# A change to a kernel

A Trainium2 kernel in Tile. Each change is traced through the code before it is run; then its result is given, and at the end why.

## The inputs

From the reference program:

~~~python
kernel_name = 'mk_cond_resid_d2_seqx_r8_66e575'
~~~

The reference program's inputs, by name, type and shape:

~~~text
x: float32 [8, 128, 512]
itok_B_0_15: int32 [8]
itok_Bx16_0_63: int32 [8, 16]
itok_B_207_1644: int32 [8]
L0_cond_weight: float32 [16, 512, 512]
L1_cond_Wq: float32 [4096, 512]
L1_cond_Wk: float32 [1024, 512]
L1_cond_Wv: float32 [1024, 512]
L1_cond_Wo: float32 [512, 4096]
L1_cond_q_norm_w: float32 [128]
L1_cond_k_norm_w: float32 [128]
L1_cond_k_cache: float32 [64, 32, 8, 128]
L1_cond_v_cache: float32 [64, 32, 8, 128]
~~~

## The kernel

This version passes the check below. Lines that stand in the diff are not repeated here, as marked.

~~~python
import math
from contextlib import ExitStack
import numpy as np
import concourse.bass as bass
import concourse.tile as tile
from concourse import mybir
from concourse.masks import make_identity
from concourse._compat import with_exitstack
FP = mybir.dt.float32
I32 = mybir.dt.int32
AF = mybir.ActivationFunctionType
ALU = mybir.AluOpType
AX = mybir.AxisListType
PSUM = bass.MemoryType.PSUM
P = 128
B = 8
S = 128
HID = 512
KC = HID // P
D = 128
HQ, HK = 32, 8
REP = HQ // HK
PAGES, PSIZE, NPP = 64, 32, 16
# ... lines 24 to 29 stand in the diff
GQ = HQ // G
THETA = 10000.0
EPS = 1e-6
SCALE = 1.0 / float(np.sqrt(D))
NEG = -1e30
TWO_PI_1 = 6.28125
TWO_PI_2 = math.floor((2 * math.pi - TWO_PI_1) * 2**20) / 2**20
TWO_PI_3 = 2 * math.pi - TWO_PI_1 - TWO_PI_2
ROUND = 1.5 * 2**23
PI_BELOW = 3.1415925
@with_exitstack
def lora_then_paged_attention(
    ctx: ExitStack,
    tc: tile.TileContext,
    x: bass.AP,
    adapter_ids: bass.AP,
    block_table: bass.AP,
    seqlens: bass.AP,
    lora_w: bass.AP,
    wq: bass.AP,
    wk: bass.AP,
    wv: bass.AP,
    wo: bass.AP,
    q_norm_w: bass.AP,
    k_norm_w: bass.AP,
    k_cache: bass.AP,
    v_cache: bass.AP,
    inv_freq: bass.AP,
# ... lines 58 to 220 stand in the diff
            nc.vector.scalar_tensor_tensor(
# ... lines 222 to 310 stand in the diff
                t[:, :, hi : hi + H2],
                SW[:, table, b, lo : lo + H2].unsqueeze(1).to_broadcast([P, heads, H2]),
                ALU.mult,
# ... lines 314 to 449 stand in the diff
    "itok_Bx16_0_63",
    "itok_B_207_1644",
    "L0_cond_weight",
    "L1_cond_Wq",
    "L1_cond_Wk",
    "L1_cond_Wv",
    "L1_cond_Wo",
    "L1_cond_q_norm_w",
    "L1_cond_k_norm_w",
    "L1_cond_k_cache",
    "L1_cond_v_cache",
]
_OUT = ((B, S, HID), "float32")
def _inv_freq():
    e = np.arange(0, D, 2, dtype=np.float32) / np.float32(D)
    power = np.power(THETA, e.astype(np.float64)).astype(np.float32)
    return np.float32(1.0) / power
def kernel(**inputs):
    import concourse.bacc as bacc
    from concourse.bass_utils import run_bass_kernel_spmd
    nc = bacc.Bacc("TRN2", target_bir_lowering=False, num_devices=1)
    arrays = {f"in_{name}_dram": np.ascontiguousarray(inputs[name]) for name in _INS}
    arrays["in_inv_freq_dram"] = _inv_freq()
    args = [
        nc.dram_tensor(name, a.shape, mybir.dt.from_np(a.dtype), kind="ExternalInput").ap()
        for name, a in arrays.items()
    ]
    shape, dtype = _OUT
    args.append(
        nc.dram_tensor("out_0_dram", shape, mybir.dt.from_np(np.dtype(dtype)), kind="ExternalOutput").ap()
    )
    with tile.TileContext(nc) as tc:
        lora_then_paged_attention(tc, *args)
    r = run_bass_kernel_spmd(nc, [arrays], core_ids=[0])
    return r.results[0]["out_0_dram"]
~~~

## The check

Each version is built for the chip and then run in the instruction-level simulator with its race detector on. The run must end, and the outputs must be finite and agree with the reference within bounds. A version can fail by a data race, a semaphore race, a deadlock, NaN or inf, wrong values, a read of memory that it has not written, or a refusal by the build. The simulator fills memory that was never written with NaN and refuses most reads of bytes that still belong to an earlier tile. Tile gives a tile its slot at its first write; tiles of one tag take their slots in the order in which the code first writes them, while other ready work may be reordered; a deadlock over slots is found when the kernel is built.

## Change 1, to the kernel above

~~~diff
--- before.py
+++ after.py
@@ -24,6 +24,9 @@
 L = NPP * PSIZE
 LC = L // P
 LA = L + S
+Q4 = P // 4
+NC = LA // P
+QK = LA // 4
 NADAPT = 16
 G = 4
 GK = HK // G
@@ -58,163 +61,213 @@
     out: bass.AP,
 ):
     nc = tc.nc
-    const = ctx.enter_context(tc.tile_pool(name="const", bufs=1))
-    wts = ctx.enter_context(tc.tile_pool(name="wts", bufs=1))
-    stage = ctx.enter_context(tc.tile_pool(name="stage", bufs=3))
-    ps_sc = ctx.enter_context(tc.tile_pool(name="ps_sc", bufs=2, space=PSUM))
-    ps_tr = ctx.enter_context(tc.tile_pool(name="ps_tr", bufs=2, space=PSUM))
-    ps_mm = ctx.enter_context(tc.tile_pool(name="ps_mm", bufs=2, space=PSUM))
+    H2 = D // 2
+    GW = GK * D
+    def pool(name, bufs=1, **kw):
+        return ctx.enter_context(tc.tile_pool(name=name, bufs=bufs, **kw))
+    const = pool("const")
+    wts = pool("wts")
+    stage = pool("stage", 6)
+    lora = pool("lora")
+    cache = pool("cache")
+    values_p = pool("values", 2)
+    work = pool("work")
+    probs = pool("probs", 3)
+    turned = pool("turned", 2)
+    pts = pool("pts", 2)
+    small = pool("small", 2)
+    xch = pool("xch", 3, space=bass.MemoryType.DRAM)
+    ps_sc = pool("ps_sc", 2, space=PSUM)
+    ps_tr = pool("ps_tr", 2, space=PSUM)
+    ps_mm = pool("ps_mm", 2, space=PSUM)
+    ctx.enter_context(tc.manual_schedule())
+    ids_i = const.tile([P, B], I32, name="ids_i")
+    nc.sync.dma_start(out=ids_i, in_=adapter_ids.partition_broadcast(P))
+    acc = [const.tile([P, HID], FP, name=f"acc_{b}") for b in range(B)]
+    x1T = [const.tile([P, KC, S], FP, name=f"x1T_{b}") for b in range(B)]
+    def load_x(b, eng=None):
+        (eng or nc.sync).dma_start(out=acc[b], in_=x[b])
+    load_x(0, nc.scalar)
+    par = const.tile([P, 1], I32, name="par")
+    nc.gpsimd.iota(par, pattern=[[0, 1]], base=0, channel_multiplier=1)
     ident = const.tile([P, P], FP, name="ident")
     make_identity(nc, ident)
-    ids_i = const.tile([P, B], I32, name="ids_i")
-    nc.sync.dma_start(out=ids_i, in_=adapter_ids.partition_broadcast(P))
+    lora_ix = const.tile([P, HID // P, B], I32, name="lora_ix")
+    for t in range(HID // P):
+        nc.vector.scalar_tensor_tensor(
+            out=lora_ix[:, t, :],
+            in0=ids_i,
+            scalar=float(HID),
+            in1=par.to_broadcast([P, B]),
+            op0=ALU.mult,
+            op1=ALU.add,
+        )
+        if t:
+            nc.vector.tensor_scalar(
+                lora_ix[:, t, :], lora_ix[:, t, :], float(t * P), None, ALU.add
+            )
+    lora_rows = lora_w.rearrange("m o i -> (m o) i")
+    def weight_rows(kind, g, n):
+        if kind == "kv":
+            src = wk if n < 2 else wv
+            lo = g * GW + (n % 2) * P
+            return src[lo : lo + P, :]
+        if kind in ("q0", "q1"):
+            lo = (g * GQ + 4 * int(kind[1])) * D + n * P
+            return wq[lo : lo + P, :]
+        half = int(kind[1])
+        lo = (g * GQ + 4 * half) * D
+        return wo[n * P : (n + 1) * P, lo : lo + 4 * D]
+    def load_raw(dst, key):
+        kind, a, n = key
+        if kind == "lora":
+            nc.gpsimd.indirect_dma_start(
+                out=dst,
+                out_offset=None,
+                in_=lora_rows,
+                in_offset=bass.IndirectOffsetOnAxis(ap=lora_ix[:, n, a : a + 1], axis=0),
+            )
+        else:
+            nc.sync.dma_start(out=dst, in_=weight_rows(kind, a, n))
+    raw = {}
+    first = {}
+    for kind, pl, tag in (("kv", turned, "tp"), ("lora", turned, "tp"), ("q0", pts, "pT"), ("q1", pts, "pT")):
+        t = pl.tile([P, 4, REP, QK], FP, tag=tag, name=f"raw_{kind}")
+        first[kind] = t.rearrange("p a r k -> p (a r k)")
+    for n in range(4):
+        raw["lora", 0, n] = first["lora"][:, n * 512 : (n + 1) * 512]
+        load_raw(raw["lora", 0, n], ("lora", 0, n))
+    for kind in ("kv", "q0", "q1"):
+        for n in range(4):
+            raw[kind, 0, n] = first[kind][:, n * 512 : (n + 1) * 512]
+    steps = [(g, b) for g in range(G) for b in range(B)]
+    last = len(steps) - 1
+    TR = 0.11
+    turns_at = {}
+    def at(i, s, early, f, n=4, key=None):
+        turns_at.setdefault((i + s // 8, s % 8), []).append((early, n * TR, f, key))
+    def weights_at(i, s, early, *key):
+        at(i, s, early, lambda: turn_weights(key), key=key)
+    for i, (g, b) in enumerate(steps):
+        at(i, 0, True, lambda i=i: turn_q(i, 1))
+        at(i, 1, True, lambda i=i: turn_kc(i, 1))
+        at(i, 2, True, lambda i=i: turn_k(i, 1), 1)
+        if i < last:
+            at(i, 5, True, lambda i=i: turn_q(i + 1, 0))
+            at(i, 6, True, lambda i=i: turn_kc(i + 1, 0))
+            at(i, 6, False, lambda i=i: turn_k(i + 1, 0), 1)
+        if g == 0 and b + 2 < B:
+            at(i, 0, True, lambda b=b: turn_x(b + 2))
+            for n in range(4):
+                weights_at(i, 1 + n, False, "lora", b + 2, n)
+            at(i, 7, False, lambda b=b: turn_x1(b + 2))
+        if b == 0:
+            lo = 0 if i == 0 else 8
+            for n in range(4):
+                weights_at(i, lo + n // 2, False, "o0", g, n)
+            for n in range(4):
+                weights_at(i, lo + 2 + n // 2, False, "o1", g, n)
+        if b == B - 2 and g + 1 < G:
+            for k, kind in enumerate(("kv", "q0", "q1")):
+                for n in range(4):
+                    weights_at(i, 3 + 2 * k + n // 2, False, kind, g + 1, n)
+    ring = [("lora", 1, n) for n in range(4)]
+    for when in sorted(turns_at):
+        turns_at[when].sort(key=lambda t: not t[0])
+        ring += [t[3] for t in turns_at[when] if t[3]]
+    ring_at = [0]
+    used, loads_due = [0], [0]
+    def load_next():
+        if ring_at[0] < len(ring):
+            key = ring[ring_at[0]]
+            ring_at[0] += 1
+            t = stage.tile([P, 512], FP, tag="st", name="st_{}_{}_{}".format(*key))
+            load_raw(t, key)
+            raw[key] = t
+    for n in range(4):
+        load_raw(raw["kv", 0, n], ("kv", 0, n))
+    wn = const.tile([P, 2, D], FP, name="wn")
+    nc.scalar.dma_start(out=wn[:, 0, :], in_=q_norm_w.partition_broadcast(P))
+    nc.scalar.dma_start(out=wn[:, 1, :], in_=k_norm_w.partition_broadcast(P))
+    ivf = const.tile([P, H2], FP, name="ivf")
+    nc.scalar.dma_start(out=ivf, in_=inv_freq.partition_broadcast(P))
+    len_i = const.tile([P, B], I32, name="len_i")
+    nc.sync.dma_start(out=len_i, in_=seqlens.partition_broadcast(P))
     bt_i = const.tile([P, B * LC, 4], I32, name="bt_i")
     nc.sync.dma_start(
         out=bt_i.rearrange("p c q -> p (c q)"),
         in_=block_table.rearrange("b n -> (b n)").partition_broadcast(P),
     )
-    len_i = const.tile([P, B], I32, name="len_i")
-    nc.sync.dma_start(out=len_i, in_=seqlens.partition_broadcast(P))
-    acc = const.tile([P, B, HID], FP, name="acc")
-    for b in range(B):
-        nc.sync.dma_start(out=acc[:, b, :], in_=x[b])
-    wn = const.tile([P, 2, D], FP, name="wn")
-    nc.scalar.dma_start(out=wn[:, 0, :], in_=q_norm_w.partition_broadcast(P))
-    nc.scalar.dma_start(out=wn[:, 1, :], in_=k_norm_w.partition_broadcast(P))
-    ivf = const.tile([P, D // 2], FP, name="ivf")
-    nc.scalar.dma_start(out=ivf, in_=inv_freq.partition_broadcast(P))
-    par = const.tile([P, 1], I32, name="par")
-    nc.gpsimd.iota(par, pattern=[[0, 1]], base=0, channel_multiplier=1)
-    lora_ix = const.tile([P, B], I32, name="lora_ix")
-    nc.vector.scalar_tensor_tensor(
-        out=lora_ix,
-        in0=ids_i,
-        scalar=float(HID // 4),
-        in1=par.to_broadcast([P, B]),
-        op0=ALU.mult,
-        op1=ALU.add,
-    )
+    for n in range(4):
+        load_raw(raw["q0", 0, n], ("q0", 0, n))
+    load_x(1)
+    for n in range(4):
+        load_raw(raw["q1", 0, n], ("q1", 0, n))
+    load_x(2)
     slot = const.tile([P, 1], I32, name="slot")
     for r in range(4):
         nc.gpsimd.iota(
             slot[32 * r : 32 * r + 32, :], pattern=[[0, 1]], base=0, channel_multiplier=G
         )
     row_ix = const.tile([P, G, B * LC], I32, name="row_ix")
-    for r in range(4):
-        rows = slice(32 * r, 32 * r + 32)
-        nc.vector.scalar_tensor_tensor(
-            out=row_ix[rows, 0, :],
-            in0=bt_i[rows, :, r],
-            scalar=float(PSIZE * G),
-            in1=slot[rows, :].to_broadcast([32, B * LC]),
-            op0=ALU.mult,
-            op1=ALU.add,
-        )
-    for g in range(1, G):
-        nc.vector.tensor_scalar(row_ix[:, g, :], row_ix[:, 0, :], float(g), None, ALU.add)
-    flip = [0]
-    def evacuate(dst, src):
-        flip[0] += 1
-        if flip[0] % 3 == 0:
-            nc.vector.tensor_copy(dst, src)
-        else:
-            nc.scalar.copy(dst, src)
-    def transposed(dst, blocks, name):
-        t = ps_tr.tile([P, 4, P], FP, tag="tr", name=name)
-        n = len(blocks)
-        for j, blk in enumerate(blocks):
-            nc.tensor.transpose(t[:, j, :], blk, ident)
-        evacuate(dst, t[:, :n, :])
-    wqT = [None]
-    wkvT = [None]
-    woT = [None]
-    def prepare_qkv(g):
-        wqT[0] = wts.tile([P, KC, GQ * D], FP, tag="wqT", name=f"wqT_{g}")
-        wkvT[0] = wts.tile([P, KC, 2 * GK * D], FP, tag="wkvT", name=f"wkvT_{g}")
-        rows_q, rows_k = GQ * D, GK * D
-        pieces = [(wq[g * rows_q + r : g * rows_q + r + 256], wqT[0], r) for r in range(0, rows_q, 256)]
-        pieces.append((wk[g * rows_k : (g + 1) * rows_k], wkvT[0], 0))
-        pieces.append((wv[g * rows_k : (g + 1) * rows_k], wkvT[0], rows_k))
-        for n, (src, dst, at) in enumerate(pieces):
-            st = stage.tile([P, 2, HID], FP, tag="st", name=f"st_{g}_{n}")
-            nc.sync.dma_start(out=st, in_=src.rearrange("(t p) k -> p t k", p=P))
-            for t in range(2):
-                transposed(
-                    dst[:, :, at + t * P : at + (t + 1) * P],
-                    [st[:, t, c * P : (c + 1) * P] for c in range(KC)],
-                    f"wt_{g}_{n}_{t}",
-                )
-    def prepare_o(g):
-        woT[0] = wts.tile([P, GQ, HID], FP, tag="woT", name=f"woT_{g}")
-        for t in range(HID // P):
-            st = stage.tile([P, GQ, D], FP, tag="st", name=f"sto_{g}_{t}")
-            nc.sync.dma_start(
-                out=st.rearrange("p h d -> p (h d)"),
-                in_=wo[t * P : (t + 1) * P, g * GQ * D : (g + 1) * GQ * D],
-            )
-            for h in range(0, GQ, 4):
-                transposed(
-                    woT[0][:, h : h + 4, t * P : (t + 1) * P],
-                    [st[:, h + j, :] for j in range(4)],
-                    f"wot_{g}_{t}_{h}",
-                )
-    x1T = const.tile([P, KC, B * S], FP, name="x1T")
-    lora_rows = lora_w.rearrange("m (p j) i -> (m p) (j i)", j=4)
-    with tc.tile_pool(name="lora", bufs=2) as lora:
-        raw = {}
-        def gather_lora(b):
-            raw[b] = lora.tile([P, 4 * HID], FP, tag="wr", name=f"wr_{b}")
-            nc.gpsimd.indirect_dma_start(
-                out=raw[b],
-                out_offset=None,
-                in_=lora_rows,
-                in_offset=bass.IndirectOffsetOnAxis(ap=lora_ix[:, b : b + 1], axis=0),
-            )
-        gather_lora(0)
-        gather_lora(1)
-        prepare_qkv(0)
-        for b in range(B):
-            xT = lora.tile([P, KC, S], FP, tag="xT", name=f"xT_{b}")
-            transposed(xT, [acc[:, b, c * P : (c + 1) * P] for c in range(KC)], f"x_{b}")
-            wr = raw[b].rearrange("p (j i) -> p j i", j=4)
-            wT = lora.tile([P, KC, HID], FP, tag="wT", name=f"wT_{b}")
-            for c in range(KC):
-                transposed(
-                    wT[:, c, :].rearrange("k (p j) -> k j p", j=4),
-                    [wr[:, j, c * P : (c + 1) * P] for j in range(4)],
-                    f"lw_{b}_{c}",
-                )
-            if b + 2 < B:
-                gather_lora(b + 2)
-            y = ps_mm.tile([P, HID], FP, tag="mm", name=f"y_{b}")
-            for c in range(KC):
-                nc.tensor.matmul(
-                    y, lhsT=xT[:, c, :], rhs=wT[:, c, :], start=(c == 0), stop=(c == KC - 1)
-                )
-            nc.vector.tensor_tensor(acc[:, b, :], y, acc[:, b, :], ALU.add)
-            transposed(
-                x1T[:, :, b * S : (b + 1) * S],
-                [acc[:, b, c * P : (c + 1) * P] for c in range(KC)],
-                f"x1_{b}",
-            )
-    H2 = D // 2
+    val_ix = const.tile([P, G, B, NC], I32, name="val_ix")
+    nc.gpsimd.memset(val_ix[96:128, 0, :, :], 0)
+    bt_v = bt_i.rearrange("p (b r) q -> p b (r q)", b=B)
+    def row_numbers():
+        for r in range(4):
+            rows = slice(32 * r, 32 * r + 32)
+            nc.vector.scalar_tensor_tensor(
+                out=row_ix[rows, 0, :],
+                in0=bt_i[rows, :, r],
+                scalar=float(PSIZE * G),
+                in1=slot[rows, :].to_broadcast([32, B * LC]),
+                op0=ALU.mult,
+                op1=ALU.add,
+            )
+        for a in range(4):
+            rows = slice(Q4 * a, Q4 * a + Q4)
+            n = min(NC, NPP - NC * a)
+            nc.vector.scalar_tensor_tensor(
+                out=val_ix[rows, 0, :, 0:n],
+                in0=bt_v[rows, :, NC * a : NC * a + n],
+                scalar=float(PSIZE * G),
+                in1=slot[rows, :].unsqueeze(2).to_broadcast([Q4, B, n]),
+                op0=ALU.mult,
+                op1=ALU.add,
+            )
+        for g in range(1, G):
+            nc.vector.tensor_scalar(row_ix[:, g, :], row_ix[:, 0, :], float(g), None, ALU.add)
+            nc.vector.tensor_scalar(
+                val_ix[:, g, :, :], val_ix[:, 0, :, :], float(g), None, ALU.add
+            )
     CW = const.tile([P, 2, B, D], FP, name="CW")
     SW = const.tile([P, 2, B, D], FP, name="SW")
     len_f = const.tile([P, B], FP, name="len_f")
-    nc.vector.tensor_copy(len_f, len_i)
-    with tc.tile_pool(name="rope", bufs=1) as rp:
-        par_f = rp.tile([P, 1], FP, name="par_f")
+    key_no = const.tile([P, L], FP, name="key_no")
+    nc.gpsimd.iota(
+        key_no, pattern=[[1, L]], base=0, channel_multiplier=0, allow_small_or_imprecise_dtypes=True
+    )
+    mhalf = const.tile([P, GQ + GK], FP, name="mhalf")
+    nc.gpsimd.memset(mhalf, -0.5)
+    masks = [const.tile([P, LA], FP, name=f"mask_{n}") for n in range(2)]
+    for m in masks:
+        nc.gpsimd.memset(m[:, L:LA], 0.0)
+    def rope_tables():
+        nc.vector.tensor_copy(len_f, len_i)
+        par_f = const.tile([P, 1], FP, name="par_f")
         nc.vector.tensor_copy(par_f, par)
-        pos = rp.tile([P, B], FP, name="pos")
+        pos = const.tile([P, B], FP, name="pos")
         nc.vector.tensor_scalar(pos, len_f, par_f, None, ALU.add)
-        ang = rp.tile([P, B, H2], FP, name="ang")
+        def temp(tag):
+            t = work.tile([P, 4, D], FP, tag=tag, name=f"rope_{tag}")
+            return t.rearrange("p h (u d) -> p (h u) d", u=2)
+        ang, turns, sin, cos = temp("q0"), temp("q1"), temp("sq"), temp("sw")
         nc.vector.tensor_tensor(
             ang,
             pos.unsqueeze(2).to_broadcast([P, B, H2]),
             ivf.unsqueeze(1).to_broadcast([P, B, H2]),
             ALU.mult,
         )
-        turns = rp.tile([P, B, H2], FP, name="turns")
         nc.vector.tensor_scalar(turns, ang, 1.0 / (2 * math.pi), ROUND, ALU.mult, ALU.add)
         nc.vector.tensor_scalar(turns, turns, ROUND, None, ALU.subtract)
         for part in (TWO_PI_1, TWO_PI_2, TWO_PI_3):
@@ -222,89 +275,124 @@
                 out=ang, in0=turns, scalar=-part, in1=ang, op0=ALU.mult, op1=ALU.add
             )
         nc.vector.tensor_scalar(ang, ang, PI_BELOW, -PI_BELOW, ALU.min, ALU.max)
-        sin = rp.tile([P, B, H2], FP, name="sin")
         nc.scalar.activation(sin, ang, AF.Sin)
-        cos = rp.tile([P, B, H2], FP, name="cos")
         nc.scalar.activation(cos, ang, AF.Abs)
         nc.vector.tensor_scalar(cos, cos, -1.0, math.pi / 2, ALU.mult, ALU.add)
         nc.scalar.activation(cos, cos, AF.Sin)
-        for n in range(2):
+        for n in (1, 0):
             w1 = wn[:, n, 0:H2].unsqueeze(1).to_broadcast([P, B, H2])
             w2 = wn[:, n, H2:D].unsqueeze(1).to_broadcast([P, B, H2])
-            nc.vector.tensor_tensor(CW[:, n, :, 0:H2], cos, w1, ALU.mult)
-            nc.vector.tensor_tensor(CW[:, n, :, H2:D], cos, w2, ALU.mult)
+            nc.gpsimd.tensor_tensor(CW[:, n, :, 0:H2], cos, w1, ALU.mult)
+            nc.gpsimd.tensor_tensor(CW[:, n, :, H2:D], cos, w2, ALU.mult)
             nc.vector.tensor_tensor(SW[:, n, :, H2:D], sin, w1, ALU.mult)
             nc.vector.tensor_tensor(SW[:, n, :, 0:H2], sin, w2, ALU.mult)
             nc.vector.tensor_scalar(SW[:, n, :, 0:H2], SW[:, n, :, 0:H2], -1.0, None, ALU.mult)
-    key_no = const.tile([P, L], FP, name="key_no")
-    nc.gpsimd.iota(
-        key_no, pattern=[[1, L]], base=0, channel_multiplier=0, allow_small_or_imprecise_dtypes=True
-    )
-    mhalf = const.tile([P, GQ + GK], FP, name="mhalf")
-    nc.vector.memset(mhalf, -0.5)
-    cache = ctx.enter_context(tc.tile_pool(name="cache", bufs=2))
-    work = ctx.enter_context(tc.tile_pool(name="work", bufs=2))
-    probs = ctx.enter_context(tc.tile_pool(name="probs", bufs=2 * REP))
-    pts = ctx.enter_context(tc.tile_pool(name="pts", bufs=4))
-    small = ctx.enter_context(tc.tile_pool(name="small", bufs=4))
-    steps = [(g, b) for g in range(G) for b in range(B)]
+    pending = []
+    UNIT = 0.86
+    def transposed(name, blocks, dsts, copy=None):
+        t = ps_tr.tile([P, 4, P], FP, tag="tr", name=name)
+        for j, blk in enumerate(blocks):
+            nc.tensor.transpose(t[:, j, :], blk, ident)
+        for dst, lo, n in dsts:
+            (copy or nc.scalar.copy)(dst, t[:, lo : lo + n, :])
+    def chunks(ap):
+        return [ap[:, c * P : (c + 1) * P] for c in range(KC)]
+    wT = {}
+    def turn_weights(key, copy=None):
+        kind, a, n = key
+        used[0] += 1
+        if n == 0:
+            if kind == "lora":
+                wT[kind] = lora.tile([P, KC, HID], FP, tag="wT", name=f"wT_{a}")
+            else:
+                wT[kind] = wts.tile([P, 4, 512], FP, tag=kind, name=f"w_{kind}_{a}")
+        transposed(
+            "wt_{}_{}_{}".format(*key),
+            chunks(raw.pop(key)),
+            [(wT[kind][:, :, n * P : (n + 1) * P], 0, 4)],
+            copy,
+        )
+    def turn_x(b, copy=None):
+        xT[b] = lora.tile([P, KC, S], FP, tag="xT", name=f"xT_{b}")
+        transposed(f"x_{b}", chunks(acc[b]), [(xT[b], 0, 4)], copy)
+    def turn_x1(b, copy=None):
+        transposed(f"x1_{b}", chunks(acc[b]), [(x1T[b], 0, 4)], copy)
+    xT = {}
+    def group(name, pieces, after):
+        y = [None]
+        def piece(k, operands):
+            if k == 0:
+                if len(pending) > 1:
+                    run(pending)
+                y[0] = ps_mm.tile([P, HID], FP, tag="mm", name=name)
+            lhsT, rhs = operands()
+            nc.tensor.matmul(y[0], lhsT=lhsT, rhs=rhs, start=(k == 0), stop=(k == len(pieces) - 1))
+            if k == len(pieces) - 1:
+                after(y[0])
+        return [(UNIT, lambda k=k, o=o: piece(k, o)) for k, o in enumerate(pieces)]
+    def add_to_acc(b, store=False):
+        def after(y):
+            def add():
+                nc.vector.tensor_tensor(acc[b], y, acc[b], ALU.add)
+                if store:
+                    nc.sync.dma_start(out=out[b], in_=acc[b])
+            pending.append(add)
+        return after
+    def lora_y(b):
+        return group(
+            f"y_{b}",
+            [lambda c=c: (xT[b][:, c, :], wT["lora"][:, c, :]) for c in range(KC)],
+            add_to_acc(b),
+        )
     k_rows = k_cache.rearrange("n s (g h) d -> (n s g) (h d)", g=G)
     v_rows = v_cache.rearrange("n s (g h) d -> (n s g) (h d)", g=G)
-    GW = GK * D
     class Step:
-        pass
+        def __init__(self):
+            self.kT, self.qT, self.q, self.pT, self.oT = {}, {}, {}, {}, {}
+            self.qs, self.nqs = {}, {}
     st = [Step() for _ in steps]
-    def gather(i):
+    def gather_k(i, c):
         g, b = steps[i]
         s = st[i]
-        s.kc = cache.tile([P, LC, GW], FP, tag="kc", name=f"kc_{i}")
-        s.vc = cache.tile([P, LC, GW], FP, tag="vc", name=f"vc_{i}")
-        for dst, src in ((s.kc, k_rows), (s.vc, v_rows)):
-            for c in range(LC):
-                at = b * LC + c
-                nc.gpsimd.indirect_dma_start(
-                    out=dst[:, c, :],
-                    out_offset=None,
-                    in_=src,
-                    in_offset=bass.IndirectOffsetOnAxis(ap=row_ix[:, g, at : at + 1], axis=0),
-                )
-        s.mask = work.tile([P, LA], FP, tag="mask", name=f"mask_{i}")
-        nc.gpsimd.memset(s.mask[:, L:LA], 0.0)
+        if c == 0:
+            s.kc = cache.tile([P, LC, GW], FP, tag="kc", name=f"kc_{i}")
+        at = b * LC + c
+        nc.gpsimd.indirect_dma_start(
+            out=s.kc[:, c, :],
+            out_offset=None,
+            in_=k_rows,
+            in_offset=bass.IndirectOffsetOnAxis(ap=row_ix[:, g, at : at + 1], axis=0),
+        )
+    def gather_v(i, c):
+        g, b = steps[i]
+        s = st[i]
+        if c == 0:
+            s.vc = values_p.tile([P, NC, GW], FP, tag="vc", name=f"vc_{i}")
+        rows = P if c == 0 else 3 * Q4
+        nc.gpsimd.indirect_dma_start(
+            out=s.vc[0:rows, c, :],
+            out_offset=None,
+            in_=v_rows,
+            in_offset=bass.IndirectOffsetOnAxis(ap=val_ix[0:rows, g, b, c : c + 1], axis=0),
+        )
+    def place_v(i):
+        s = st[i]
+        for t in range(4):
+            nc.sync.dma_start(out=s.vc[3 * Q4 : P, 1 + t, :], in_=s.v[Q4 * t : Q4 * t + Q4, :])
+    def make_mask(i):
+        b = steps[i][1]
         nc.vector.tensor_scalar(
-            s.mask[:, 0:L], key_no, len_f[:, b : b + 1], NEG, ALU.is_ge, ALU.mult
-        )
-    def project(i, n):
-        g, b = steps[i]
-        s = st[i]
-        if n == 0:
-            s.q = work.tile([P, GQ, D], FP, tag="q", name=f"q_{i}")
-            s.k = work.tile([P, GK, D], FP, tag="k", name=f"k_{i}")
-            s.v = work.tile([P, GW], FP, tag="v", name=f"v_{i}")
-            s.ss = small.tile([P, GQ + GK], FP, tag="ss", name=f"ss_{i}")
-        y = ps_mm.tile([P, HID], FP, tag="mm", name=f"pj_{i}_{n}")
-        w, at = (wqT[0], n * 512) if n < 2 else (wkvT[0], 0)
-        for c in range(KC):
-            nc.tensor.matmul(
-                y,
-                lhsT=x1T[:, c, b * S : (b + 1) * S],
-                rhs=w[:, c, at : at + 512],
-                start=(c == 0),
-                stop=(c == KC - 1),
-            )
-        if n < 2:
-            heads, dst, table = 4, s.q[:, 4 * n : 4 * n + 4, :], 0
-            ss = s.ss[:, 4 * n : 4 * n + 4]
-        else:
-            heads, dst, table = GK, s.k, 1
-            ss = s.ss[:, GQ : GQ + GK]
-            nc.scalar.copy(s.v, y[:, GW : 2 * GW])
+            masks[i % 2][:, 0:L], key_no, len_f[:, b : b + 1], NEG, ALU.is_ge, ALU.mult
+        )
+    def rotate(i, y, dst, ss, table, heads):
+        b = steps[i][1]
         t = y[:, 0 : heads * D].rearrange("p (h d) -> p h d", d=D)
-        sq = work.tile([P, 4, D], FP, tag="sq", name=f"sq_{i}_{n}")
+        sq = work.tile([P, 4, D], FP, tag="sq", name=f"sq_{i}_{table}")
         nc.scalar.activation(sq[:, 0:heads, :], t, AF.Square)
         nc.vector.tensor_tensor(
             dst, t, CW[:, table, b, :].unsqueeze(1).to_broadcast([P, heads, D]), ALU.mult
         )
-        sw = work.tile([P, 4, D], FP, tag="sw", name=f"sw_{i}_{n}")
+        sw = work.tile([P, 4, D], FP, tag="sw", name=f"sw_{i}_{table}")
         for lo, hi in ((0, H2), (H2, 0)):
             nc.vector.tensor_tensor(
                 sw[:, 0:heads, lo : lo + H2],
@@ -314,136 +402,275 @@
             )
         nc.gpsimd.tensor_tensor(dst, dst, sw[:, 0:heads, :], ALU.add)
         nc.vector.tensor_reduce(ss, sq[:, 0:heads, :], AX.X, ALU.add)
-        if n == 2:
-            s.rs = small.tile([P, GQ + GK], FP, tag="rs", name=f"rs_{i}")
-            nc.vector.tensor_scalar(s.ss, s.ss, 1.0 / D, EPS, ALU.mult, ALU.add)
-            nc.gpsimd.tensor_tensor(s.rs, s.ss, mhalf, ALU.pow)
-            s.qs = small.tile([P, GQ], FP, tag="qs", name=f"qs_{i}")
-            s.nqs = small.tile([P, GQ], FP, tag="nqs", name=f"nqs_{i}")
-            nc.vector.tensor_scalar(s.qs, s.rs[:, 0:GQ], SCALE, None, ALU.mult)
-            nc.vector.tensor_scalar(s.nqs, s.rs[:, 0:GQ], -SCALE, None, ALU.mult)
-            for j in range(GK):
-                nc.vector.tensor_scalar(
-                    s.k[:, j, :], s.k[:, j, :], s.rs[:, GQ + j : GQ + j + 1], None, ALU.mult
+    def norm_scales(i, n, width):
+        s = st[i]
+        ss = s.ss[n]
+        rs = small.tile([P, 6], FP, tag=f"rs{n}", name=f"rs_{i}_{n}")
+        nc.vector.tensor_scalar(ss[:, 0:width], ss[:, 0:width], 1.0 / D, EPS, ALU.mult, ALU.add)
+        nc.gpsimd.tensor_tensor(rs[:, 0:width], ss[:, 0:width], mhalf[:, 0:width], ALU.pow)
+        def rest():
+            s.qs[n] = small.tile([P, 4], FP, tag=f"qs{n}", name=f"qs_{i}_{n}")
+            s.nqs[n] = small.tile([P, 4], FP, tag=f"nqs{n}", name=f"nqs_{i}_{n}")
+            nc.vector.tensor_scalar(s.qs[n], rs[:, 0:4], SCALE, None, ALU.mult)
+            nc.vector.tensor_scalar(s.nqs[n], rs[:, 0:4], -SCALE, None, ALU.mult)
+            if n == 0:
+                for j in range(GK):
+                    nc.vector.tensor_scalar(
+                        s.k[:, j, :], s.k[:, j, :], rs[:, 4 + j : 5 + j], None, ALU.mult
+                    )
+        pending.append(rest)
+    def project(i, what):
+        g, b = steps[i]
+        s = st[i]
+        def after_kv(y):
+            s.k = work.tile([P, GK, D], FP, tag="k", name=f"k_{i}")
+            s.v = work.tile([P, GW], FP, tag="v", name=f"v_{i}")
+            s.ss = [
+                small.tile([P, 6], FP, tag=f"ss{n}", name=f"ss_{i}_{n}") for n in range(2)
+            ]
+            def rest():
+                nc.scalar.copy(s.v, y[:, GW : 2 * GW])
+                rotate(i, y, s.k, s.ss[0][:, 4:6], 1, GK)
+            pending.append(rest)
+        def after_q(n):
+            def after(y):
+                s.q[n] = work.tile([P, 4, D], FP, tag=f"q{n}", name=f"q_{i}_{n}")
+                def rest():
+                    rotate(i, y, s.q[n], s.ss[n][:, 0:4], 0, 4)
+                    norm_scales(i, n, 6 if n == 0 else 4)
+                pending.append(rest)
+            return after
+        after = after_kv if what == "kv" else after_q(int(what[1]))
+        return group(
+            f"pj_{i}_{what}",
+            [lambda c=c: (x1T[b][:, c, :], wT[what][:, c, :]) for c in range(KC)],
+            after,
+        )
+    def turn_kc(i, j, copy=None):
+        s = st[i]
+        s.kT[j] = work.tile([P, LA], FP, tag=f"kT{j}", name=f"kT_{i}_{j}")
+        transposed(
+            f"kct_{i}_{j}",
+            [s.kc[:, c, j * D : (j + 1) * D] for c in range(LC)],
+            [(s.kT[j][:, 0:L].rearrange("d (c p) -> d c p", p=P), 0, LC)],
+            copy,
+        )
+    def turn_k(i, j, copy=None):
+        s = st[i]
+        transposed(
+            f"kt_{i}_{j}",
+            [s.k[:, j, :]],
+            [(s.kT[j][:, L:LA].rearrange("d (c p) -> d c p", p=P), 0, 1)],
+            copy,
+        )
+    def turn_q(i, n, copy=None):
+        s = st[i]
+        s.qT[n] = work.tile([P, 4, S], FP, tag=f"qT{n}", name=f"qT_{i}_{n}")
+        transposed(f"qt_{i}_{n}", [s.q[n][:, h, :] for h in range(4)], [(s.qT[n], 0, 4)], copy)
+    def values(i, j):
+        s = st[i]
+        def operands(c):
+            pT = s.pT[j].rearrange("p b r (c q) -> p c (b r) q", c=NC)
+            return s.vc[:, c, j * D : (j + 1) * D], pT[:, c, :, :]
+        def after(o):
+            s.oT[j] = work.tile([P, REP, S], FP, tag=f"oT{j}", name=f"oT_{i}_{j}")
+            def copy():
+                nc.scalar.copy(
+                    s.oT[j].rearrange("p r (b q) -> p r b q", b=4),
+                    o.rearrange("p (b r q) -> p r b q", b=4, r=REP),
                 )
-    def transpose_step(i):
-        s = st[i]
-        s.kT = work.tile([P, GK, LA], FP, tag="kT", name=f"kT_{i}")
-        s.qT = work.tile([P, GQ, S], FP, tag="qT", name=f"qT_{i}")
-        for j in range(GK):
-            transposed(
-                s.kT[:, j, 0:L].rearrange("d (c p) -> d c p", p=P),
-                [s.kc[:, c, j * D : (j + 1) * D] for c in range(LC)],
-                f"kct_{i}_{j}",
-            )
-        for h in range(0, GQ, 4):
-            transposed(s.qT[:, h : h + 4, :], [s.q[:, h + j, :] for j in range(4)], f"qt_{i}_{h}")
-        transposed(s.kT[:, :, L:LA], [s.k[:, j, :] for j in range(GK)], f"kt_{i}")
-    def scores(i, j, fill=()):
-        s = st[i]
-        fill = list(fill)
-        mx = small.tile([P, REP], FP, tag="mx", name=f"mx_{i}_{j}")
-        nb = small.tile([P, REP], FP, tag="nb", name=f"nb_{i}_{j}")
-        sm = small.tile([P, REP], FP, tag="sm", name=f"sm_{i}_{j}")
-        rc = small.tile([P, REP], FP, tag="rc", name=f"rc_{i}_{j}")
-        pr = []
-        for r in range(REP):
-            h = j * REP + r
+            pending.append(copy)
+        return group(f"o_{i}_{j}", [lambda c=c: operands(c) for c in range(NC)], after)
+    def output(i):
+        g, b = steps[i]
+        s = st[i]
+        return group(
+            f"out_{i}",
+            [
+                lambda h=h: (s.oT[h // 4][:, h % 4, :], wT[f"o{h // 4}"][:, h % 4, :])
+                for h in range(GQ)
+            ],
+            add_to_acc(b, g == G - 1),
+        )
+    class Unit:
+        pass
+    def turn_p(u, r):
+        if r == 0:
+            u.tp = turned.tile([P, 4, REP, QK], FP, tag="tp", name=f"tp_{u.i}_{u.j}")
+        nc.vector.transpose(u.tp[:, :, r, :], u.p.pop(r).rearrange("q (a k) -> q a k", a=4))
+    def send(u):
+        u.scr = xch.tile([4, Q4, 4, REP * QK], FP, tag="xp", name=f"xp_{u.i}_{u.j}")
+        for b in range(4):
+            nc.sync.dma_start(
+                out=u.scr[:, :, b, :].rearrange("a i x -> i a x"),
+                in_=u.tp[Q4 * b : Q4 * b + Q4].rearrange("i a r k -> i a (r k)"),
+            )
+    def receive(u):
+        pT = pts.tile([P, 4, REP, QK], FP, tag="pT", name=f"pT_{u.i}_{u.j}")
+        nc.sync.dma_start(
+            out=pT.rearrange("p b r k -> p (b r k)"),
+            in_=u.scr.rearrange("a i b x -> (a i) (b x)"),
+        )
+        st[u.i].pT[u.j] = pT
+    def run(queue):
+        calls = list(queue)
+        queue.clear()
+        for f in calls:
+            f()
+    both = [0]
+    def either(dst, src):
+        both[0] += 1
+        if both[0] % 2:
+            nc.scalar.copy(dst, src)
+        else:
+            nc.vector.tensor_copy(dst, src)
+    def flush(pieces=()):
+        for _, f in pieces:
+            f()
+        while pending:
+            run(pending)
+    turn_x(0, nc.scalar.copy)
+    for n in range(4):
+        turn_weights(("kv", 0, n), nc.scalar.copy)
+    row_numbers()
+    for n in range(4):
+        turn_weights(("lora", 0, n), either)
+    for _ in range(6):
+        load_next()
+    for c in range(LC):
+        gather_k(0, c)
+    for c in range(NC):
+        gather_v(0, c)
+    for _, f in lora_y(0):
+        f()
+    for n in range(4):
+        turn_weights(("q0", 0, n), nc.scalar.copy)
+    flush()
+    turn_x1(0, nc.scalar.copy)
+    turn_x(1, nc.scalar.copy)
+    rope_tables()
+    pj = project(0, "kv")
+    flush(pj)
+    for n in range(4):
+        turn_weights(("q1", 0, n), nc.scalar.copy)
+    flush(project(0, "q0"))
+    for n in range(4):
+        turn_weights(("lora", 1, n), either)
+        load_next()
+    for _, f in lora_y(1):
+        f()
+    turn_kc(0, 0, nc.scalar.copy)
+    flush()
+    turn_x1(1, nc.scalar.copy)
+    turn_q(0, 0, nc.scalar.copy)
+    turn_k(0, 0, nc.scalar.copy)
+    flush(project(0, "q1"))
+    used[0] = 0
+    make_mask(0)
+    place_v(0)
+    prev = None
+    to_read = []
+    for i, (g, b) in enumerate(steps):
+        s = st[i]
+        main = []
+        if i:
+            main += values(i - 1, 0)
+        if i < last:
+            main += project(i + 1, "kv") + project(i + 1, "q0")
+        if g == 0 and b + 2 < B:
+            main += lora_y(b + 2)
+        if i:
+            main += values(i - 1, 1)
+        if i < last:
+            main += project(i + 1, "q1")
+        if i:
+            main += output(i - 1)
+        unit = None
+        for h in range(8):
+            j, r = h // 4, h % 4
+            if r == 0:
+                unit = Unit()
+                unit.i, unit.j, unit.p = i, j, {}
+                unit.mx, unit.nb, unit.sm, unit.rc = (
+                    small.tile([P, REP], FP, tag=t, name=f"{t}_{i}_{j}")
+                    for t in ("mx", "nb", "sm", "rc")
+                )
             sc = ps_sc.tile([P, 1024], FP, tag="sc", name=f"sc_{i}_{h}")
             for lo, hi in ((0, L), (L, LA)):
                 nc.tensor.matmul(
-                    sc[:, lo:hi], lhsT=s.qT[:, h, :], rhs=s.kT[:, j, lo:hi], start=True, stop=True
+                    sc[:, lo:hi], lhsT=s.qT[j][:, r, :], rhs=s.kT[j][:, lo:hi], start=True, stop=True
                 )
             p = probs.tile([P, LA], FP, tag="p", name=f"p_{i}_{h}")
+            unit.p[r] = p
+            one = slice(r, r + 1)
             nc.vector.tensor_tensor_reduce(
                 out=p,
                 in0=sc[:, 0:LA],
-                in1=s.mask,
+                in1=masks[i % 2],
                 scale=1.0,
                 scalar=-3.0e38,
                 op0=ALU.add,
                 op1=ALU.max,
-                accum_out=mx[:, r : r + 1],
-            )
-            nc.vector.tensor_tensor(
-                nb[:, r : r + 1], mx[:, r : r + 1], s.nqs[:, h : h + 1], ALU.mult
-            )
+                accum_out=unit.mx[:, one],
+            )
+            nc.vector.tensor_tensor(unit.nb[:, one], unit.mx[:, one], s.nqs[j][:, one], ALU.mult)
+            run(pending)
+            turns = turns_at.pop((i, h), [])
+            for early, _, f, _ in turns:
+                if early:
+                    f()
             nc.scalar.activation(
-                p,
-                p,
-                AF.Exp,
-                bias=nb[:, r : r + 1],
-                scale=s.qs[:, h : h + 1],
-                accum_out=sm[:, r : r + 1],
-            )
-            nc.vector.reciprocal(rc[:, r : r + 1], sm[:, r : r + 1])
-            nc.gpsimd.tensor_scalar(p, p, rc[:, r : r + 1], 1.0, ALU.mult, ALU.mult)
-            pr.append(p)
-            if fill:
-                fill.pop(0)()
-        for f in fill:
+                p, p, AF.Exp, bias=unit.nb[:, one], scale=s.qs[j][:, one], accum_out=unit.sm[:, one]
+            )
+            if prev is not None:
+                u, pr = prev
+                turn_p(u, pr)
+                if pr == REP - 1:
+                    send(u)
+                    to_read.append((8 * i + h, u))
+            while to_read and to_read[0][0] < 8 * i + h:
+                receive(to_read.pop(0)[1])
+            ahead = sum(c for k in range(h + 1, 8) for _, c, _, _ in turns_at.get((i, k), []))
+            mine = sum(t[1] for t in turns)
+            share = (sum(c for c, _ in main) + ahead + mine) / (8 - h) - mine
+            took = 0.0
+            while main and (h == 7 or took + main[0][0] / 2 <= share):
+                cost, f = main.pop(0)
+                f()
+                took += cost
+            for early, _, f, _ in turns:
+                if not early:
+                    f()
+            nc.vector.reciprocal(unit.rc[:, one], unit.sm[:, one])
+            nc.gpsimd.tensor_scalar(p, p, unit.rc[:, one], 1.0, ALU.mult, ALU.mult)
+            prev = (unit, r)
+            if i < last:
+                if h in (2, 3):
+                    gather_k(i + 1, 2 * h - 4)
+                    gather_k(i + 1, 2 * h - 3)
+                if h in (5, 6):
+                    gather_v(i + 1, 2 * h - 10)
+                    gather_v(i + 1, 2 * h - 9)
+                if h == 6:
+                    place_v(i + 1)
+                if h == 7:
+                    gather_v(i + 1, 4)
+                    pending.append(lambda i=i: make_mask(i + 1))
+            if g == 0 and h == 0 and b + 3 < B:
+                load_x(b + 3)
+            while loads_due[0]:
+                loads_due[0] -= 1
+                load_next()
+            loads_due[0], used[0] = used[0], 0
+    run(pending)
+    turn_p(*prev)
+    send(prev[0])
+    receive(prev[0])
+    pieces = output(last)
+    for part in (values(last, 0), pieces[0:4], values(last, 1), pieces[4:]):
+        for _, f in part:
             f()
-        s.pr = getattr(s, "pr", {})
-        s.pr[j] = pr
-    def values(i, j):
-        s = st[i]
-        if j == 0:
-            s.oT = work.tile([P, GQ, S], FP, tag="oT", name=f"oT_{i}")
-        o = ps_mm.tile([P, HID], FP, tag="mm", name=f"o_{i}_{j}")
-        pr = s.pr.pop(j)
-        n = LA // P
-        pT = {}
-        def turn(c):
-            pT[c] = pts.tile([P, REP, S], FP, tag="pT", name=f"pT_{i}_{j}_{c}")
-            transposed(pT[c], [p[:, c * P : (c + 1) * P] for p in pr], f"pt_{i}_{j}_{c}")
-        turn(0)
-        for c in range(n):
-            if c + 1 < n:
-                turn(c + 1)
-            v = s.vc[:, c, :] if c < LC else s.v
-            nc.tensor.matmul(
-                o,
-                lhsT=v[:, j * D : (j + 1) * D],
-                rhs=pT[c].rearrange("p r q -> p (r q)"),
-                start=(c == 0),
-                stop=(c == n - 1),
-            )
-        evacuate(s.oT[:, j * REP : (j + 1) * REP, :].rearrange("p r q -> p (r q)"), o)
-    def output(i):
-        g, b = steps[i]
-        y = ps_mm.tile([P, HID], FP, tag="mm", name=f"out_{i}")
-        for h in range(GQ):
-            nc.tensor.matmul(
-                y, lhsT=st[i].oT[:, h, :], rhs=woT[0][:, h, :], start=(h == 0), stop=(h == GQ - 1)
-            )
-        nc.vector.tensor_tensor(acc[:, b, :], y, acc[:, b, :], ALU.add)
-        if g == G - 1:
-            nc.sync.dma_start(out=out[b], in_=acc[:, b, :])
-        st[i] = None
-    gather(0)
-    for n in range(3):
-        project(0, n)
-    transpose_step(0)
-    scores(0, 0)
-    last = len(steps) - 1
-    for i, (g, b) in enumerate(steps):
-        fill = []
-        if i < last:
-            gather(i + 1)
-            fill = [lambda n=n: project(i + 1, n) for n in range(3)]
-        scores(i, 1, fill)
-        if i:
-            output(i - 1)
-        if b == 0:
-            prepare_o(g)
-        values(i, 0)
-        if b == B - 2 and g + 1 < G:
-            prepare_qkv(g + 1)
-        if i < last:
-            transpose_step(i + 1)
-            scores(i + 1, 0)
-        values(i, 1)
-    output(last)
+        run(pending)
 _INS = [
     "x",
     "itok_B_0_15",
~~~

### Trace

**Step 1. Inventory.**
- Hunk 1 adds `Q4=32`, `NC=5`, `QK=160`.
- Hunk 2 rebuilds the pools. It adds `manual_schedule()`, per-batch `acc`/`x1T`, a reshaped `lora_ix`, raw loads staged in the `tp`/`pT` tags, the `turns_at` table, the stage ring of 6, and `val_ix`. Rope temporaries move to `work`.
- Hunk 3 adds `pending`, `turn_weights`, `group`, `lora_y`, split gathers, `place_v` and two masks.
- Hunk 4 splits norms and projections. Probabilities go through a DVE transpose, a DRAM tile and back. A paced loop pops `main`.

**Step 2. Does SBUF hold?**
- Const: acc 16384 + x1T 16384 + CW/SW 16384 + masks 5120 + key_no 2048 + wn 1024 + ident/bt_i/row_ix 1536 + val_ix 640 + ivf 256 + lora_ix 128 + mhalf 64 + seven tiles of 32 = 60192.
- wts 5×8192 = 40960; stage 12288; lora 10240; cache 4096; values 10240.
- work 8×2048 + 2048 + 5120 = 23552; probs 7680; turned 20480; pts 20480; small 12×2×32 = 768.
- The sum is 210976 against about 208 KiB usable (the Trainium skill's SBUF page). It fits by about 1,900 bytes.
- PSUM is 2×2 + 2 + 2 = 8 banks.

**Step 3. Is the key order consistent?**
The 32×32 transpose puts `p[32b+j, 160a+32c+i]` at partition 32b+i, place (a, r, 32c+j). `send` stores it at scr[a,i,b,x], and `receive` puts it on partition 32a+i. Chunk c therefore holds key 160a+32c+i, which is page 5a+c. `val_ix` takes `bt_v[..., NC*a : NC*a+n]` with n = 5,5,5,1. For a=3, c=1..4 the keys are 512 and up, and `place_v` writes those into `vc[96:128, 1+t]`. Every V row has a writer.

**Step 4. Slots in `ps_mm`.**
`if len(pending) > 1: run(pending)` comes before each new group. At most one unevacuated result is left when a new one starts, so two slots suffice.

**Step 5. The stage ring.**
The prelude loads 10 keys and uses 4, leaving 6. Step 0 uses 2, 3, 3, 3 at h=0..3. Loads arrive 0, 2, 3, 3, so 6, 8, 11 keys are available when 5, 8, 11 are needed at h=1, 2, 3. No `raw.pop` misses, and each new load follows a use that frees a slot.

**Step 6. When is the LoRA weight tile complete, and when is it read?**
Writers: `weights_at(i, 1 + n, False, "lora", b + 2, n)` runs late at h=1,2,3,4. Each call writes only `wT[kind][:, :, n * P : (n + 1) * P]`, and n=0 makes a new tile in the one-slot tag `wT`.
Reader: `wT["lora"][:, c, :]` takes all 512 columns, so even c=0 needs n=3. Late turns come after the `while main` loop of their h. Does the pacing hold the reader back until after h=4?

Step i=0: `main` is kv 4, q0 4, lora_y(2) 4, q1 4, which is 16 pieces of 0.86. Turn costs by h are:
- h0 1.76 (turn_q, turn_x, two o0)
- h1 1.76
- h2 0.11+0.44+0.88 = 1.43
- h3 1.32
- h4 0.44
- h5 0.44
- h6 0.55
- h7 0.44

The sum is 8.14. The trips:
- h0: (13.76+8.14)/8 − 1.76 = 0.98, one piece.
- h1: (12.90+6.38)/7 − 1.76 = 0.99, one piece (2 in all).
- h2: (12.04+4.62)/6 − 1.43 = 1.35; 0.86+0.43 = 1.29 fits, two pieces (4).
- h3: (10.32+3.19)/5 − 1.32 = 1.38, two (6).
- h4: (8.60+1.87)/4 − 0.44 = 2.178; 1.72+0.43 = 2.15 fits, three (9).

The ninth piece, index 8, is lora_y(2) with c=0. It is issued in the h=4 main loop, before that h's late turn of n=3. Columns 384..511 of `wT_2` have no writer at that point, and their bytes last belonged to `wT_1`.

**Step 7. Is that only a hair's-breadth case?**
Take i=1: `main` is values 5, kv 4, q0 4, lora 4, values 5, q1 4, output 4 = 30 pieces, with turns 0.88, 0.88, 0.55, 0.44, 0.44, 0.44, 0.55, 0.44 = 4.62.
- h0: 30.42/8 − 0.88 = 2.92, three.
- h1: 26.96/7 − 0.88 = 2.97, three (6).
- h2: 23.50/6 − 0.55 = 3.37, four (10).
- h3: 19.51/5 − 0.44 = 3.46, four (14).

Index 13 is lora_y(3) c=0, issued at h=3 with both n=2 and n=3 absent. At h4 four more pieces finish the group, still before the n=3 turn. The gap is wide here, and rounding at i=0 cannot rescue the kernel. Tile makes a later write wait for an earlier read; it does not bring a later-coded writer ahead of the reader, least of all under `manual_schedule`.

**Step 8. Could a slot deadlock be found at build first?**
- `vc(i+1)` is first written at h=5 after main. At i=1, 22 pieces are done by then (18 at h4, plus four), and values(i-1,1) ends exactly at 22. For a plain step the counts are 3,3,3,4,4,3 = 20 against 18 needed.
- `kc(i+1)` starts at h=2, after `turn_kc(i,1)` at h=1.
- From i=1 on `q0(i+1)` is complete at 13 pieces by h=3, at i=0 at 8 pieces by h=4, and is turned at h=5.
- `pT(i,0)` arrives at h=5, after values(i-1,0) ended by h=2.
- `k(i+1)` is written from h=3 on, after `turn_k(i,1)` at h=2.
- `xT` is rewritten at h=0, after the previous lora_y.
- The new kv weights at b=6 start late at h=3, after the first nine pieces, of which the last four read the old ones.

No cycle appears. `wT_2` itself takes its slot at h=1, after all of lora_y(1), so it has the slot and merely lacks data.

**Step 9. Operand rules.**
The matmul's rhs `[P,16,32]` against a `[P,512]` output has equal element counts; the Trainium skill does not say whether the builder wants equal ranks. GpSimd operands stay in SBUF. The 32-partition slices of `bt_v`, `slot` and `val_ix` start in the same quadrant. Some doubt about a build refusal remains.

**Step 10. Forecast.**
The certain fault is the matmul of lora_y reading `wT["lora"]` columns whose transposes are coded later, first at i=0, h=4 and again at i=1, h=3. The slot's bytes there still belong to the earlier tile `wT_1`, and the simulator is expected to refuse that read. Wrong values would follow only if it let the read through. Build refusal ranks below as merely possible.

Verdict before the run: it reads memory that it has not written, or goes out of bounds (chance of passing: 6 in 100).

### Result

The version read memory that it had not written, or went out of bounds.

~~~text
RuntimeError: Attempt to read data for sbuf tensor wT_2_605 (id: 100) accessed memory that's potentially conflicting with
  - wT_1_453 (line 306, id: 76)
~~~

## Trying a fix

Steps 6 and 7 found it: `wT_2_605` (id 100) is `lora_y(2)`'s weight tile, read before its n=3 turn; `wT_1_453` (line 306, id 76) is the slot's earlier tile. All four turns must precede the read, at the latest early at h=3.

~~~diff
--- before.py
+++ after.py
@@ -160,5 +160,5 @@
             at(i, 0, True, lambda b=b: turn_x(b + 2))
             for n in range(4):
-                weights_at(i, 1 + n, False, "lora", b + 2, n)
+                weights_at(i, n, True, "lora", b + 2, n)
             at(i, 7, False, lambda b=b: turn_x1(b + 2))
         if b == 0:
~~~

The four turns now run early at h=0..3. Repaced, `lora_y` first reads at h=5 for i=0 and at h=3 for i=1, after that trip's early turns. The stage ring then uses 3, 3, 3, 3 with 6, 6, 9, 12 keys available, so none is missing. For i=1, `values(i-1,1)` still ends at piece 22 in h=5, before `gather_v`. Space is unchanged; a refusal or hidden fault elsewhere remains the risk. Chance of passing: 77 in 100.

The patched version read memory that it had not written, or went out of bounds.

~~~text
RuntimeError: Attempt to read data for sbuf tensor mask_1_190 (id: 43) accessed memory that's partially uninitialized
~~~

### A second try, on top of the first

The first fault is gone: no `wT` tile is named any more, and a second fault that it hid now shows. `mask_1_190` (id 43) is `masks[1]`. Its memset fills only columns L to LA; columns 0 to L come from `make_mask`. At i=0, h=7 the change does `pending.append(lambda i=i: make_mask(i + 1))`, after the main pieces. The next trip, i=1, h=0, issues `tensor_tensor_reduce` with `in1=masks[i % 2]` before its `run(pending)`, so the read precedes the writer. Later steps would read the mask of two steps earlier. The writer must be issued before that read. Calling `make_mask` directly at h=7 does this; the target mask was last read in step i-1. Running all of `pending` ahead of the reduce would reorder unrelated work.

~~~diff
--- before.py
+++ after.py
@@ -656,5 +656,5 @@
                 if h == 7:
                     gather_v(i + 1, 4)
-                    pending.append(lambda i=i: make_mask(i + 1))
+                    make_mask(i + 1)
             if g == 0 and h == 0 and b + 3 < B:
                 load_x(b + 3)
~~~

Every mask is now written in code order before its step's first reduce, and alternate steps use different tiles. The pacing is untouched, since `make_mask` was not a main piece; `pending` is emptied at the next h=0 before any group starts. The other operands read there, `qT`, `kT` and `nqs` of index 0, are produced by h=6. A fault still hidden in the exchange of probabilities or in a later step remains possible. Chance of passing: 80 in 100.

The patched version passed the check.

The run after the first try got past the read of `wT_2` and stopped at the first reduce of i=1, before that step's `lora_y`; the run that passed bears out both cures. Both keep the change's design, and the patched version was not run on a chip. What is given up is the late place of the four LoRA weight turns and the mask's deferral. Try 1's "at the latest early at h=3" holds only while `lora_y` keeps its place in `main`. Try 2's "emptied" is false: q1's `rest` appends again. Its stale mask would reach head 0 only.

## Why change 1 failed

The deciding rule is the code's own order together with the message: a reader coded before its writer gets no dependency on it. It holds for the deferred mask too. Before the change, each batch filled all of `wT` before its matmuls, and `gather` wrote the next mask before its `scores`. A chip would be harmed too: the matmul would use batch 1's adapter columns (not run).

The trace in hindsight. Steps 6 and 7 decided it, and step 6's pacing holds on a recount. Step 7 gives `output` four pieces, but `for h in range(GQ)` makes eight, so `main` holds 34 and h=0 to 3 take four each; index 13 still falls at h=3, so its conclusion stands. The counts in step 8 carry the same slip: by the end of h=5's main loop, 25 pieces are done at i=1 and 23 in a plain step, still enough for `vc`. Step 1 puts the two masks in hunk 3, but `masks` is made in hunk 2. The space sum of step 2 also holds. The result settles step 9's doubt about a build refusal and step 8's search for a slot cycle, since the program was built and run.

The trace missed a second fault, the mask deferred past its first reader, which the run after the first try showed. It comes later than i=0, h=4, so the forecast of the first message stands. The patched version has neither fault.

To carry over. When a hand-paced schedule interleaves producers and consumers from separate queues, run the pacing arithmetic for each kind of trip and confirm that every slice a consumer reads is coded before it. Do the same for work put on a deferred list, against the first reader of its result that follows the point where it is put on the list: the list must be run before that reader is issued.
